# A change to a kernel

A Trainium2 kernel in Tile for eight cores. Each change is traced through the code before it is run; then its result is given, and at the end why.

## The inputs

From the reference program:

~~~python
kernel_name = 'mk_flamingo_gated_d1_seqx_r4_dae9aa'
~~~

The reference program's inputs, by name, type and shape, before any split over the cores:

~~~text
x: bfloat16 [64, 128, 256]
ctx_1024: bfloat16 [64, 128, 256]
mask_BxSxS2_ff1: bfloat16 [64, 128, 128]
g_xattn: bfloat16 [1]
g_ffn: bfloat16 [1]
L0_xattn_Wq: bfloat16 [256, 256]
L0_xattn_bq: bfloat16 [256]
L0_xattn_Wk: bfloat16 [256, 256]
L0_xattn_bk: bfloat16 [256]
L0_xattn_Wv: bfloat16 [256, 256]
L0_xattn_bv: bfloat16 [256]
L0_xattn_Wo: bfloat16 [256, 256]
L0_xattn_bo: bfloat16 [256]
L0_ffn_gate_w: bfloat16 [8, 256]
L0_ffn_w_gate: bfloat16 [8, 1024, 256]
L0_ffn_w_up: bfloat16 [8, 1024, 256]
L0_ffn_w_down: bfloat16 [8, 256, 1024]
~~~

## The kernel

This version passes the check below. Parts that the changes do not touch are left out, as marked.

~~~python
import bisect
import heapq
import numpy as np
from concourse import bass_isa, mybir
from concourse.replica_groups import get_cc_xor_peer_info
F32 = mybir.dt.float32
BF = mybir.dt.bfloat16
I32 = mybir.dt.int32
AF = mybir.ActivationFunctionType
OP = mybir.AluOpType
AX = mybir.AxisListType
ALL8 = ("core_a", "core_b", "hbm")
NB = 8
GB = 4
NG = 2
E = 8
K = 32
# ... lines 18 to 34 left out
class Plan:
# ... lines 36 to 39 left out
    def add(self, name, where, deps, fn, acq=(), rel=(), at=0.0, each=None):
        self.tasks[name] = dict(name=name, where=where, deps=list(deps), fn=fn, acq=acq, rel=rel, at=at, all=dict(each or {}), n=len(self.tasks))
    def ranks(self):
        T = self.tasks
        self.outs = {n: [] for n in T}
        for n, t in T.items():
            for d in t["deps"]:
                self.outs[d].append(n)
        rank = {}
        for n in sorted(T, key=lambda n: -T[n]["n"]):
            stack = [n]
            while stack:
                m = stack[-1]
                todo = [o for o in self.outs[m] if o not in rank]
                if todo:
                    stack += todo
                    continue
                stack.pop()
                t = T[m]
# ... lines 59 to 65 stand in the diff
        events, seq, done = [], [], {}
        avail, near = [], {}
        def post(at, kind, what):
# ... lines 69 to 80 stand in the diff
                        slots[tag] += 1
            i = 0
            while i < len(avail):
                n = avail[i][2]
                t = T[n]
                i += 1
                if t["acq"]:
                    if any(slots[tag] < t["acq"].count(tag) for tag in t["acq"]):
                        continue
                if t["all"]:
                    e, d = "all", t["all"]["wait"]
                    for each, cost in t["all"].items():
                        if each != "wait":
# ... lines 94 to 101 stand in the diff
                for tag in t["acq"]:
                    slots[tag] -= 1
                done[n] = end = now + d, e
                seq.append((now, e, n))
                if t["rel"]:
                    post(now + d + wire, 1, t["rel"])
                for o in self.outs[n]:
                    miss[o] -= 1
                    if not miss[o]:
                        at = T[o]["at"]
# ... lines 112 to 117 stand in the diff
        assert len(seq) == len(T), [n for n in T if n not in done][:20]
# ... lines 119 to 125 stand in the diff
    PE, DVE, ACT, POOL, SP = nc.tensor, nc.vector, nc.scalar, nc.gpsimd, nc.sync
    groups = [list(range(8))]
    x_in, ctx_in, mask_in = ins["x"], ins["ctx_1024"], ins["mask_BxSxS2_ff1"]
    out = outs[0]
    table = nc.inline_tensor(_consts(), name="ktable")
    with (
        tc.sbuf_pool(name="big", bufs=1) as big,
        tc.sbuf_pool(name="work", bufs=2) as wk,
        tc.psum_pool(name="psA", bufs=2) as psA,
        tc.psum_pool(name="psB", bufs=1) as psB,
    ):
        def t(shape, dt, name):
            return big.tile(shape, dt, name=name)
        early_cm = tc.sbuf_pool(name="early", bufs=1)
        early = early_cm.__enter__()
        def te(shape, dt, name):
            return early.tile(shape, dt, name=name)
        wnat = te([128, 3, 8, 256], BF, "wnat")
        xs = te([128, NB, 256], BF, "xs")
        xnT, cT, qEO, kT = {}, {}, {}, {}
        wT = te([128, 4, 2, 256], BF, "wT")
        cs = te([128, NB, 256], BF, "cs")
        mb = te([128, NB, 128], BF, "mb")
# ... lines 149 to 155 left out
        gg = t([128, 2], BF, "gg")
# ... lines 157 to 172 left out
        with nc.allow_non_contiguous_dma(reason="small bias columns"):
            SP.dma_start(out=bk[:], in_=ins["L0_xattn_bk"][:].rearrange("(c p) -> p c", p=128))
            SP.dma_start(out=bqr, in_=ins["L0_xattn_bq"][:].unsqueeze(0))
# ... lines 176 to 179 left out
            SP.dma_start(out=gg[:, 0:1], in_=ins["g_xattn"][:].partition_broadcast(128))
            SP.dma_start(out=gg[:, 1:2], in_=ins["g_ffn"][:].partition_broadcast(128))
# ... lines 182 to 190 left out
        order = tc.manual_schedule(engines={mybir.EngineType.DVE, mybir.EngineType.Activation, mybir.EngineType.PE, mybir.EngineType.Pool})
        order.__enter__()
        ident = t([128, 128], BF, "ident")
        identf = cst[:, 0:128]
        sE, sO = cst[:, 128:129], cst[:, 129:130]
        iota = cst[:, 130:162]
# ... lines 197 to 202 left out
        va = te([128, NB, 16, 17], BF, "va")
        POOL.memset(va[:, :, :, 16:17], 1.0)
# ... lines 205 to 208 left out
        one = t([128, 1], BF, "one")
        DVE.memset(one[:], 1.0)
        xb = t([128, NB, 256], F32, "xb")
        x1 = xb
        brow = te([128, 256], F32, "brow")
        wall = [t([128, 8, 2048], BF, f"wall{i}") for i in range(3)]
        xinT = [t([128, 2, E, GB * K], BF, f"xinT{g}") for g in range(NG)]
        GT = [t([128, E, 128], BF, f"GT{g}") for g in range(NG)]
        em = GT[1]
        gwT = t([128, 2, 8], BF, "gwT")
        rden = t([128, NB, 16], F32, "rden")
        xn2 = [wk.tile([128, GB, 256], BF, name=f"xn2_{g}", bufs=1) for g in range(NG)]
        xe = wk.tile([128, E, 256], BF, name="xe", bufs=1)
        L = {}
        wown = {}
        plan = Plan({"tr": 2, "mm": 2, "S": 2, "pt": 2, "at": 2, "aT": 1, "sg": 2})
        def task(name, where, deps, fn, acq=(), rel=(), at=0.0, each=None):
            plan.add(name, where, deps, fn, acq, rel, at, each)
        def trps():
# ... lines 228 to 233 stand in the diff
            else:
                ACT.copy(dst, src)
        def pair(ap):
            return ap.rearrange("p (a b) -> p a b", a=2)
        for name, at in dict(x0=2.5, x0b=2.9, cst=2.75, W1=3.2, c0=4.0, bk=4.7, bq=4.8, W0=5.0, e0=6.5, W2=6.9, mb0=7.3, gg=8.1, bv=8.5, e1=10.5,
                             W3=10.9, bo=11.1, x1=11.9, c1=12.7, mb1=13.2, e2=15.0, gw=15.2).items():
            task(name, {"load": 0.0}, [], None, at=at)
        task("ident", {"D": 0.14}, ["cst"], lambda e: DVE.tensor_copy(ident[:], cst[:, 0:128]))
        task("bias", {"D": 0.07}, ["bk"], lambda e: DVE.tensor_copy(bk_f[:], bk[:]))
        task("tanh", {"A": 0.1}, ["gg"], lambda e: ACT.activation(tg[:], gg[:], AF.Tanh))
        for w in (1, 0, 2, 3):
            def f(e, w=w):
                L["wp", w] = p = trps()
                for dk in range(2):
                    for ot in range(2):
                        PE.transpose(p[:, (dk * 2 + ot) * 128:(dk * 2 + ot + 1) * 128], wproj[:, w, ot, dk * 128:(dk + 1) * 128], ident[:])
            task(f"wt{w}", {"P": 0.43}, ["ident", f"W{w}"], f, acq=("tr",))
            def f(e, w=w):
                src = pair(L.pop(("wp", w))[:, 0:512])
                if w < 3:
                    copy(e, wT[:, w], src)
                else:
                    DVE.tensor_scalar(wT[:, 3], src, tg[:, 0:1], None, OP.mult)
            task(f"w{w}", {"D": 0.34, "A": 0.49} if w < 3 else {"D": 0.4}, [f"wt{w}"] + (["tanh"] if w == 3 else []), f, rel=("tr",))
        for g in range(NG):
            for h in range(2):
                b0 = g * GB + 2 * h
                def f(e, g=g, h=h, b0=b0):
# ... lines 262 to 268 left out
                    DVE.tensor_scalar(ve[:], mv[:, :, 1], 1e-5, None, OP.add)
                task(f"ln{g},{h}", {"D": 1.0}, ["x1" if g else ("x0", "x0b")[h]] + ([f"la{g - 1},{h}"] if g else []), f)
                def f(e, g=g, h=h):
                    L["rs", g, h] = rs = wk.tile([128, 2], F32, name="rs1")
                    POOL.tensor_tensor(rs[:], L.pop(("ve", g, h))[:], ph[:, 0:2], OP.pow)
                task(f"lp{g},{h}", {"G": 0.67}, [f"ln{g},{h}"], f)
                def f(e, g=g, h=h, b0=b0):
                    L["xn", g, h] = xn = early.tile([128, 2, 256], BF, name="xn1", tag="xn1", bufs=2)
                    mv, rs = L.pop(("mv", g, h)), L.pop(("rs", g, h))
                    for i in range(2):
                        DVE.tensor_scalar(xn[:, i], xs[:, b0 + i], mv[:, i, 0:1], rs[:, i:i + 1], OP.subtract, OP.mult)
                task(f"la{g},{h}", {"D": 0.52}, [f"lp{g},{h}"] + ([f"xt{g - 1},{h}"] if g else []) + ([f"la{g},0"] if h else []), f)
                def f(e, g=g, h=h):
                    src = L.pop(("xn", g, h))
                    L["tx", g, h] = p = trps()
                    for dk in range(2):
                        for i in range(2):
                            PE.transpose(p[:, dk * 256 + i * 128: dk * 256 + (i + 1) * 128], src[:, i, dk * 128:(dk + 1) * 128], ident[:])
                task(f"xt{g},{h}", {"P": 0.28 if g else 0.43}, [f"la{g},{h}", "ident"], f, acq=("tr",))
                def f(e, g=g, h=h):
                    if g not in xnT:
                        xnT[g] = early.tile([128, 2, 512], BF, name="xT", tag="xT", bufs=1)
                    copy(e, xnT[g][:, :, h * 256:(h + 1) * 256], pair(L.pop(("tx", g, h))[:, 0:512]))
                task(f"xT{g},{h}", {"D": 0.34, "A": 0.49}, [f"xt{g},{h}"] + (["q0,0p", "q0,1p"] if g else []), f, rel=("tr",))
                def f(e, g=g, h=h):
                    L["q", g, h] = p = mmps()
                    for c in range(2):
                        pc = p[:, c * 256:(c + 1) * 256]
                        PE.matmul(pc, lhsT=bqr[:, c * 128:(c + 1) * 128], rhs=one[32:33, 0:1].to_broadcast([1, 256]), start=True, stop=False)
                        for dk in range(2):
                            PE.matmul(pc, lhsT=wT[:, 0, dk, c * 128:(c + 1) * 128], rhs=xnT[g][:, dk, h * 256:(h + 1) * 256], start=False, stop=dk == 1)
                task(f"q{g},{h}p", {"P": 0.8 if g else 1.1}, [f"xT{g},{h}", "w0", "bq"], f, acq=("mm",))
                for par in range(2):
                    def f(e, g=g, h=h, par=par):
                        if g not in qEO:
                            qEO[g] = early.tile([128, 2, GB, 2, 128], BF, name=f"qEO{g}", tag=("qEO", "cs")[g], bufs=1)
                        pv = L["q", g, h][:].rearrange("p (c b q) -> p c b q", c=2, b=2)
                        dst = qEO[g][:, :, 2 * h:2 * h + 2, par]
                        sc = (sE, sO)[par]
                        if e == "A":
                            ACT.activation(dst, pv, AF.Identity, scale=sc)
                        else:
                            DVE.tensor_scalar(dst, pv, sc, None, OP.mult)
                    deps = [f"q{g},{h}p", "cst"] + (["ct1"] if g else []) + ([f"q{g},{h},0"] if par else [])
                    task(f"q{g},{h},{par}", {"A": 0.52, "D": 0.67}, deps, f, rel=("mm",) if par else ())
            def f(e, g=g):
                src = cs[:, g * GB:(g + 1) * GB]
                L["tc", g] = p = trps()
                for dk in range(2):
                    for bl in range(GB):
                        PE.transpose(p[:, dk * 512 + bl * 128: dk * 512 + (bl + 1) * 128], src[:, bl, dk * 128:(dk + 1) * 128], ident[:])
            task(f"ct{g}", {"P": 0.55 if g else 0.86}, [f"c{g}", "ident"], f, acq=("tr",))
            def f(e, g=g):
                cT[g] = early.tile([128, 2, 512], BF, name="cT", tag="cT", bufs=1)
                copy(e, cT[g][:], pair(L.pop(("tc", g))[:]))
            task(f"cT{g}", {"D": 0.6, "A": 0.9}, [f"ct{g}"] + (["k0,0p", "k0,1p", "v0,0p", "v0,1p"] if g else []), f, rel=("tr",))
            for c in range(2):
                def f(e, g=g, c=c):
                    L["k", g, c] = p = mmps()
                    for dk in range(2):
                        PE.matmul(p[:], lhsT=wT[:, 1, dk, c * 128:(c + 1) * 128], rhs=cT[g][:, dk], start=dk == 0, stop=dk == 1)
                task(f"k{g},{c}p", {"P": 0.5 if g else 0.85}, [f"cT{g}", "w1"], f, acq=("mm",))
                def f(e, g=g, c=c):
                    if g not in kT:
                        kT[g] = early.tile([128, 2, 512], BF, name=f"kT{g}", tag=("kT", "wproj")[g], bufs=1)
# ... lines 334 to 347 left out
                def f(e, g=g, h=h):
                    b = g * GB + h * 2
                    copy(e, va[:, b:b + 2, :, 0:16], L.pop(("v", g, h))[:].rearrange("p (b h d) -> p b h d", b=2, h=16))
# ... lines 351 to 353 left out
            def f(e, g=g):
                L["mt", g] = p = trps()
                for bl in range(GB):
                    PE.transpose(p[:, bl * 128:(bl + 1) * 128], mb[:, g * GB + bl], ident[:])
            g and task(f"mt{g}", {"P": 0.3}, [f"mb{g}", "ident"], f, acq=("tr",))
            def f(e, g=g):
                src = L.pop(("mt", g))[:, 0:512].rearrange("p (b q) -> p b q", b=GB)
                ACT.activation(em[:, g * GB:(g + 1) * GB], src, AF.Exp, bias=neg[:, 0:1], scale=1e9)
# ... lines 362 to 365 left out
        def f(e):
            L["brow"] = pb = mmps()
            for dk in range(2):
                PE.matmul(pb[:, 0:256], lhsT=bvT[:, dk:dk + 1].to_broadcast([128, 128]), rhs=wT[:, 3, dk], start=dk == 0, stop=dk == 1)
# ... lines 370 to 373 left out
            task(f"xb{b}", {"G": 0.63}, ["brow", "x1" if b >= GB else "x0b"], lambda e, b=b: POOL.tensor_tensor(xb[:, b], xs[:, b], brow[:], OP.add))
        def f(e):
            L["gw"] = p = trps()
            for dk in range(2):
                PE.transpose(p[:, dk * 8:(dk + 1) * 8], gw[:, dk * 128:(dk + 1) * 128], ident[0:8, 0:8])
        task("gwt", {"P": 0.1}, ["gw", "ident"], f, acq=("tr",))
        task("gwT", {"D": 0.1, "A": 0.1}, ["gwt"], lambda e: copy(e, gwT[:], pair(L.pop("gw")[:, 0:16])), rel=("tr",))
        col = tc.collective(replica_groups=groups, shared_outs=[w[:] for w in wall], sems=3)
        cc = col.__enter__()
        for w in range(3):
            for h in range(2):
                def f(e, w=w, h=h):
                    L["e", w, h] = p = trps()
                    for i in range(8):
                        if w < 2:
                            src = wnat[:, w, i, h * 128:(h + 1) * 128]
                        else:
                            ik = h * 4 + i // 2
# ... lines 392 to 394 left out
                def f(e, w=w, h=h):
                    if w not in wown:
                        wown[w] = early.tile([128, 2048], BF, name="wown", tag="wown", bufs=2)
                    copy(e, wown[w][:, h * 1024:(h + 1) * 1024], L.pop(("e", w, h))[:])
                task(f"ew{w},{h}", {"D": 0.6, "A": 0.9}, [f"et{w},{h}"] + (["ag0", "ew1,0", "ew1,1"] if w == 2 else []), f, rel=("tr",))
            def f(e, w=w):
                L["inc", w] = cc.remote_dma_broadcast_einops(wall[w][:], wown[w][:], remote_sem=cc.sems[w], repeat="R p c -> S p R c")
# ... lines 402 to 404 left out
        for b in range(NB):
            g, bl = b // GB, b % GB
            for h in range(2):
                def f(e, b=b, g=g, bl=bl, h=h):
                    L["S", b, h] = S = psA.tile([128, 2, 512], F32, name="S", tag="S")
# ... lines 410 to 415 left out
                prev = ([f"s{b},0"] if h else ([f"s{b - 1},1"] if b else [])) + ([f"p{b - 1},{h}"] if b else [])
# ... lines 417 to 426 left out
                task(f"p{b},{h}", {"A": 0.86}, [f"s{b},{h}"] + ([f"p{b},0"] if h else []) + (["et2,0", "et2,1"] if b > 5 else []) + ([f"o{b - 2}"] if h == 0 and 2 <= b < 6 else []), f,
                     acq=("pt",) if h == 0 and b < 6 else (), rel=("S",))
                if not g:
                    continue
                def f(e, b=b, h=h):
                    p = L["pt", b][:, 2 * h:2 * h + 2].rearrange("p j (i q) -> p (j i) q", q=128)
                    (DVE if e == "D" else POOL).tensor_tensor(p, p, em[:, b].unsqueeze(1).to_broadcast([128, 8, 128]), OP.mult)
# ... lines 434 to 444 left out
            def f(e, b=b):
                o = L.pop(("o", b))
                L["at", b] = at = wk.tile([128, 16, 16], BF, name="at")
                DVE.tensor_tensor(at[:], o[:, :, 0:16], rden[:, b].unsqueeze(2).to_broadcast([128, 16, 16]), OP.mult)
            task(f"a{b}", {"D": 0.34}, [f"ar{b}"], f, acq=("at",), rel=("mm",))
            def f(e, b=b):
                at = L.pop(("at", b))
                L["ta", b] = p = trps()
                for dk in range(2):
                    PE.transpose(p[:, dk * 128:(dk + 1) * 128], at[:].rearrange("p h d -> p (h d)")[:, dk * 128:(dk + 1) * 128], ident[:])
            task(f"ta{b}", {"P": 0.14}, [f"a{b}"], f, acq=("tr",), rel=("at",))
            def f(e, b=b):
                L["aT", b] = aT = wk.tile([128, 2, 128], BF, name="aT", bufs=1)
                copy(e, aT[:], pair(L.pop(("ta", b))[:, 0:256]))
            task(f"aT{b}", {"D": 0.2, "A": 0.3}, [f"ta{b}"], f, acq=("aT",), rel=("tr",))
            def f(e, b=b):
                aT = L.pop(("aT", b))
                L["y", b] = p = mmps()
                for dk in range(2):
                    PE.matmul(p[:, 0:256], lhsT=aT[:, dk], rhs=wT[:, 3, dk], start=dk == 0, stop=dk == 1)
# ... lines 465 to 467 left out
            def f(e, b=b):
                L["st2", b] = st = wk.tile([128, 6], F32, name="st2", bufs=2)
                DVE.bn_stats(st[:], x1[:, b])
            task(f"ls{b}", {"D": 0.34}, [f"r{b}"] + ([f"lv{b - 2}"] if b > 1 else []), f)
            def f(e, b=b):
                L["mv2", b] = mv = wk.tile([128, 2], F32, name="mv2", bufs=4)
                DVE.bn_aggr(mv[:], L.pop(("st2", b))[:])
            task(f"lv{b}", {"D": 0.08}, [f"ls{b}"] + ([f"lb{b - 4}"] if b > 3 else []), f)
            def f(e, b=b):
                L["ve2", b] = ve = wk.tile([128, 1], F32, name="ve2", bufs=4)
                DVE.tensor_scalar(ve[:], L["mv2", b][:, 1:2], 1e-5, None, OP.add)
            task(f"le{b}", {"D": 0.07}, [f"lv{b}"], f)
            def f(e, b=b):
                L["rs2", b] = rs = wk.tile([128, 1], F32, name="rs2", bufs=4)
                POOL.tensor_tensor(rs[:], L.pop(("ve2", b))[:], ph[:, 0:1], OP.pow)
            task(f"lq{b}", {"G": 0.51}, [f"le{b}"], f)
            task(f"lb{b}", {"D": 0.34, "G": 1.2}, [f"lq{b}"],
                 lambda e, b=b, g=g, bl=bl: (DVE if e == "D" else POOL).tensor_scalar(xn2[g][:, bl], x1[:, b], L.pop(("mv2", b))[:, 0:1], L.pop(("rs2", b))[:], OP.subtract, OP.mult))
            def f(e, b=b, g=g, bl=bl):
                L["tn", b] = p = trps()
                for dk in range(2):
                    PE.transpose(p[:, dk * 128:(dk + 1) * 128], xn2[g][:, bl, dk * 128:(dk + 1) * 128], ident[:])
            task(f"tn{b}", {"P": 0.14}, [f"lb{b}"], f, acq=("tr",))
            def f(e, b=b, g=g, bl=bl):
                if ("x2T", g) not in L:
                    L["x2T", g] = wk.tile([128, 2, GB, 128], BF, name="x2T", bufs=1)
                copy(e, L["x2T", g][:, :, bl], pair(L.pop(("tn", b))[:, 0:256]))
# ... lines 495 to 498 left out
        def redo(g):
            sc = wk.tile([128, 512], F32, name="g_sc", tag="P", bufs=1)
            mx = wk.tile([128, 512], F32, name="g_mx", tag="Gt", bufs=1)
            pe = wk.tile([128, 512], BF, name="g_pe", tag="sg", bufs=2)
            at = wk.tile([128, 16, 16], BF, name="g_at", tag="w0", bufs=1)
# ... lines 504 to 507 left out
            def bank(dt):
                return psB.tile([128, 512 if dt == F32 else 1024], dt, name="tr", tag="tr", bufs=2)
            if g:
                additive(g)
            for bl in range(GB):
                b = g * GB + bl
                for j in range(4):
                    r = slice(32 * j, 32 * j + 32)
                    S = bank(F32)
# ... lines 517 to 542 left out
                POOL.tensor_tensor(rd[:, 1:2], rd[:, 0:1], ph[:, 0:1], OP.pow)
                DVE.tensor_scalar(xn2[g][:, bl], x1[:, b], mv[:, 0:1], rd[:, 1:2], OP.subtract, OP.mult)
                p = bank(BF)
                for dk in range(2):
                    PE.transpose(p[:, dk * 128:(dk + 1) * 128], xn2[g][:, bl, dk * 128:(dk + 1) * 128], ident[:])
                DVE.tensor_copy(L["x2T", g][:, :, bl], pair(p[:, 0:256]))
            if g:
                ACT.activation(rd[:, 2:3], rd[:, 0:1], AF.Silu)
        for g in range(NG):
            def f(e, g=g):
                r = rden[:, g * GB:(g + 1) * GB].rearrange("p b h -> p (b h)")
                lo = wk.tile([128, GB * 16], F32, name="lo", tag="sel", bufs=1)
                DVE.tensor_scalar(lo[:], r, 1e-20, None, OP.is_ge)
                L["cnt", g] = cnt = wk.tile([128, 1], F32, name="cnt")
                DVE.scalar_tensor_tensor(lo[:], r, 1e20, lo[:], OP.is_le, OP.mult, accum_out=cnt[:])
            task(f"fa{g}", {"D": 0.4}, [f"a{g * GB + i}" for i in range(GB)], f)
            def f(e, g=g):
                L["fl", g] = p = mmps()
                PE.matmul(p[0:1, 0:1], lhsT=L.pop(("cnt", g))[:], rhs=onesf[:], start=True, stop=True)
            task(f"fb{g}", {"P": 0.15}, [f"fa{g}"], f, acq=("mm",))
            task(f"fc{g}", {"D": 0.1}, [f"fb{g}"], lambda e, g=g: DVE.tensor_copy(flag[:, g:g + 1], L.pop(("fl", g))[0:1, 0:1]), rel=("mm",))
            def f(e, g=g):
                good = nc.values_load(flag[0:1, g:g + 1], engines=(mybir.EngineType.PE, mybir.EngineType.DVE, mybir.EngineType.Activation, mybir.EngineType.Pool),
                                      min_val=0, max_val=128 * 64)
                with tc.If(good != 128 * 64, preferred_fallthrough_block=False):
                    redo(g)
            task(f"if{g}", {"none": 0.0}, [f"fc{g}"] + [f"xT2{g * GB + i}" for i in range(GB)] + (["gT0p"] + [f"ga0,{i}" for i in range(GB)] if g else []), f,
                 acq=("tr", "tr", "sg"), rel=("tr", "tr", "sg"), each={"P": 1.2, "D": 0.5, "A": 0.5, "G": 0.5, "wait": 1.2})
        for g in range(NG):
            def f(e, g=g):
                L["lg", g] = pl = mmps()
                for bl in range(GB):
                    for dk in range(2):
                        PE.matmul(pl[:, bl * 8:(bl + 1) * 8], lhsT=L["x2T", g][:, dk, bl], rhs=gwT[:, dk], start=dk == 0, stop=dk == 1)
            task(f"lg{g}", {"P": 0.25}, [f"if{g}", "gwT"], f, acq=("mm",))
            def f(e, g=g):
                lg = L.pop(("lg", g))[:, 0:GB * 8].rearrange("p (b e) -> p b e", b=GB)
                mx = wk.tile([128, GB], F32, name="mx")
                DVE.tensor_reduce(mx[:], lg, AX.X, OP.max)
                L["df", g] = df = wk.tile([128, GB, 8], F32, name="df", bufs=1)
                DVE.tensor_tensor(df[:], lg, mx[:].unsqueeze(2).to_broadcast([128, GB, 8]), OP.subtract)
            task(f"ra{g}", {"D": 0.35}, [f"lg{g}"], f, rel=("mm",))
            def f(e, g=g):
                L["ex", g] = ex = wk.tile([128, GB, 8], F32, name="ex", bufs=1)
                df = L.pop(("df", g))
                if g == 0:
                    ACT.activation(ex[:], df[:], AF.Exp)
                else:
                    POOL.tensor_tensor(ex[:], euler[:], df[:], OP.pow)
            task(f"rb{g}", {"A": 0.12} if g == 0 else {"G": 5.4}, [f"ra{g}"], f)
            def f(e, g=g):
                ex = L.pop(("ex", g))
                sm = wk.tile([128, GB], F32, name="sm")
                DVE.tensor_reduce(sm[:], ex[:], AX.X, OP.add)
# ... lines 597 to 599 left out
                DVE.tensor_tensor(af[:], ex[:], rsm[:].unsqueeze(2).to_broadcast([128, GB, 8]), OP.mult)
            task(f"rc{g}", {"D": 0.56}, [f"rb{g}"], f)
            def f(e, g=g):
                L["afg", g] = afg = wk.tile([128, GB * 8], BF, name="afg")
                POOL.tensor_scalar(afg[:], L["af", g][:].rearrange("p b e -> p (b e)"), tg[:, 1:2], None, OP.mult)
            task(f"rg{g}", {"G": 0.34}, [f"rc{g}", "tanh"], f)
            def f(e, g=g):
                L["pa", g] = pa = mmps()
                PE.transpose(pa[0:32, 0:128], L["af", g][:].rearrange("p b e -> p (b e)"), identf)
            task(f"rd{g}", {"P": 0.2}, [f"rc{g}"], f, acq=("mm",))
            def f(e, g=g):
                L["w0", g] = w0 = wk.tile([32, 128], F32, name="w0", bufs=1)
                DVE.tensor_copy(w0[:], L.pop(("pa", g))[0:32, 0:128])
            task(f"re{g}", {"D": 0.2}, [f"rd{g}"], f, rel=("mm",))
            for r in range(4):
                def f(e, g=g, r=r):
                    L["m8", g] = m8 = wk.tile([32, 8], F32, name="m8")
                    DVE.max(m8[:], L["w0", g][:])
# ... lines 618 to 620 left out
            def f(e, g=g):
                L["sel", g] = sel = wk.tile([32, 128], F32, name="sel", bufs=1)
                DVE.tensor_scalar(sel[:], L.pop(("w0", g))[:], 0.0, None, OP.is_lt)
            task(f"rl{g}", {"D": 0.14}, [f"rk{g},3"], f)
            def f(e, g=g):
                L["cum", g] = cum = wk.tile([32, 128], F32, name="cum", bufs=1)
                DVE.tensor_tensor_scan(cum[:], cst[0:32, 130:131].to_broadcast([32, 128]), L["sel", g][:], 0.0, OP.mult, OP.add)
            task(f"ru{g}", {"D": 0.34}, [f"rl{g}"], f)
            def f(e, g=g):
                L["pm", g] = pm = wk.tile([32, 128], F32, name="pm", bufs=1)
                DVE.tensor_tensor(pm[:], L.pop(("cum", g))[:], L.pop(("sel", g))[:], OP.mult)
            task(f"rp{g}", {"D": 0.2}, [f"ru{g}"], f)
            def f(e, g=g):
                L["pp", g] = pp = mmps()
                PE.transpose(pp[:, 0:32], L.pop(("pm", g))[:], identf[0:32, 0:32])
            task(f"rm{g}", {"P": 0.15}, [f"rp{g}"], f, acq=("mm",))
            def f(e, g=g):
                L["pos", g] = pos = wk.tile([128, GB, E], F32, name="pos", bufs=1)
                DVE.tensor_copy(pos[:], L.pop(("pp", g))[:, 0:32].rearrange("p (b e) -> p b e", b=GB))
            task(f"rn{g}", {"D": 0.1}, [f"rm{g}"], f, rel=("mm",))
            for bl in range(GB):
# ... lines 642 to 654 stand in the diff
                    for dk in range(2):
                        PE.matmul(px[:, dk * 256:(dk + 1) * 256], lhsT=xn2[g][:, bl, dk * 128:(dk + 1) * 128], rhs=L["P", g][:, bl].rearrange("p e k -> p (e k)"), start=True, stop=True)
                task(f"ga{g},{bl}", {"P": 0.43}, [f"P{g},{bl}", f"lb{g * GB + bl}"], f, acq=("mm",))
                task(f"ge{g},{bl}", {"D": 0.6, "A": 0.49}, [f"ga{g},{bl}"],
# ... lines 659 to 666 stand in the diff
            for w in range(3):
                cc.wait_inc(cc.sems[w], L["inc", w], acquire=[wall[w][:]])
            col.__exit__(None, None, None)
        task("gathered", {"none": 0.0}, ["share2"], f)
# ... lines 671 to 743 stand in the diff
                        b0, b1 = g * GB + lo, g * GB + hi
                        if r:
                            peer = get_cc_xor_peer_info(arm.logical % 128, r, node_id_4=arm.node_id_4)
                            gc.remote_dma(gath[:, r, b0:b1], ob[:, lo:hi], remote_sem=gc.sems[sem], pid=peer.peer_pid,
                                          routing_id=peer.peer_routing_id, dma_engine_mask=peer.peer_dma_mask)
                        else:
                            if lo == 0:
                                gc.wait_entry_barrier(synchronizes=[gath[:]])
                            n = 0
                            for s in range(1, 8):
                                q = get_cc_xor_peer_info((arm.logical % 128) ^ s, s, node_id_4=arm.node_id_4)
                                n += bin(q.peer_dma_mask).count("1")
                            gc.wait_inc(gc.sems[sem], n, acquire=[gath[:, :, b0:b1]])
                            for s in range(8):
                                src = ob[:, lo:hi] if s == 0 else gath[:, s, b0:b1]
                                SP.dma_start(out=out[s * NB + b0: s * NB + b1].rearrange("b p d -> p b d"), in_=src)
            task(f"send{g}", {"G": 0.5}, [f"ob{g},{bl}" for bl in range(GB)], f)
        sequence, _ = plan.order()
        for e, n in sequence:
            if plan.tasks[n]["fn"] is not None:
                plan.tasks[n]["fn"](e)
        L["gcol"].__exit__(None, None, None)
        L["late"].__exit__(None, None, None)
        order.__exit__(None, None, None)
~~~

## The check

Each version is built for the chip and then run in the instruction-level simulator with its race detector on. The run must end, and the outputs must be finite and agree with the reference within bounds. A version can fail by a data race, a semaphore race, a deadlock, NaN or inf, wrong values, a read of memory that it has not written, or a refusal by the build. The simulator fills memory that was never written with NaN and refuses most reads of bytes that still belong to an earlier tile. Tile gives a tile its slot at its first write; tiles of one tag take their slots in the order in which the code first writes them, while other ready work may be reordered; a deadlock over slots is found when the kernel is built.

## Change 1, to the kernel above

~~~diff
--- before.py
+++ after.py
@@ -59,7 +59,7 @@
                 cost = t["all"]["wait"] if t["all"] else min(t["where"].values())
                 rank[m] = cost + max([rank[o] + self.WIRE for o in self.outs[m]], default=0.0)
         return rank
-    def run(self, rank):
+    def run(self, rank, only, hold):
         T, wire = self.tasks, self.WIRE
         free, slots = {}, dict(self.slots)
         miss = {n: len(t["deps"]) for n, t in T.items()}
@@ -69,12 +69,14 @@
             heapq.heappush(events, (at, len(seq), kind, what))
         for n, t in T.items():
             if not miss[n]:
+                near[n] = t["at"]
                 post(t["at"], 0, n)
         while events:
             now = events[0][0]
             while events and events[0][0] <= now + 1e-9:
                 _, _, kind, what = heapq.heappop(events)
                 if kind == 0:
+                    near.pop(what, None)
                     bisect.insort(avail, (-rank[what], T[what]["n"], what))
                 elif kind == 1:
                     for tag in what:
@@ -94,8 +96,13 @@
                             free[each] = max(free.get(each, 0.0), now) + cost
                             post(free[each], 2, None)
                 else:
-                    end, e, d = min((max(free.get(e, 0.0), now) + d, e, d) for e, d in t["where"].items())
+                    if n in only:
+                        e, d = only[n], t["where"][only[n]]
+                    else:
+                        end, e, d = min((max(free.get(e, 0.0), now) + d, e, d) for e, d in t["where"].items())
                     if free.get(e, 0.0) > now + 1e-9:
+                        continue
+                    if any(due < now + d - 0.1 and only.get(m, e) == e and e in T[m]["where"] and rank[m] > rank[n] + hold for m, due in near.items()):
                         continue
                     free[e] = now + d
                     post(now + d, 2, None)
@@ -112,6 +119,7 @@
                         for q in T[o]["deps"]:
                             fin, by = done[q]
                             at = max(at, fin + (0.0 if by == "P" and "P" in T[o]["where"] else wire))
+                        near[o] = at
                         post(at, 0, o)
                 i -= 1
                 del avail[i]
@@ -119,7 +127,7 @@
         return max(f for f, _ in done.values()), seq
     def order(self):
         rank = self.ranks()
-        span, seq = self.run(rank)
+        span, seq = self.run(rank, {}, 6.0)
         return [(e, n) for _, e, n in seq], seq
 def kernel(tc, ins, outs):
     nc = tc.nc
@@ -228,6 +236,8 @@
             return psB.tile([128, 1024], BF, name="tr", tag="tr", bufs=2)
         def mmps():
             return psB.tile([128, 512], F32, name="mm", tag="mm", bufs=2)
+        def trps_f():
+            return psB.tile([128, 512], F32, name="tr", tag="tr", bufs=2)
         def copy(e, dst, src):
             if e == "D":
                 DVE.tensor_copy(dst, src)
@@ -642,13 +652,13 @@
                 def f(e, g=g, bl=bl):
                     if bl == 0:
                         L["P", g] = wk.tile([128, GB, E, K], BF, name="P", bufs=1)
-                    DVE.tensor_tensor(L["P", g][:, bl], iota.unsqueeze(1).to_broadcast([128, E, K]), L["pos", g][:, bl].unsqueeze(2).to_broadcast([128, E, K]), OP.is_equal)
+                    (DVE if e == "D" else POOL).tensor_tensor(L["P", g][:, bl], iota.unsqueeze(1).to_broadcast([128, E, K]), L["pos", g][:, bl].unsqueeze(2).to_broadcast([128, E, K]), OP.is_equal)
                 old = [f"gt0,{i}" for i in range(GB)] + [f"ga0,{i}" for i in range(GB)] if g and bl == 0 else []
-                task(f"P{g},{bl}", {"D": 0.34}, [f"P{g},{bl - 1}" if bl else f"rn{g}"] + old, f)
+                task(f"P{g},{bl}", {"D": 0.34, "G": 0.63} if g else {"D": 0.34}, [f"P{g},{bl - 1}" if bl else f"rn{g}"] + old, f)
                 def f(e, g=g, bl=bl):
                     if bl == 0:
-                        L["Gt", g] = wk.tile([128, E, GB, K], BF, name="Gt", bufs=1)
-                    POOL.tensor_tensor(L["Gt", g][:, :, bl], L["P", g][:, bl], L["afg", g][:, bl * 8:(bl + 1) * 8].unsqueeze(2).to_broadcast([128, E, K]), OP.mult)
+                        L["Gt", g] = wk.tile([128, GB, E, K] if g else [128, E, GB, K], BF, name="Gt", bufs=1)
+                    POOL.tensor_tensor(L["Gt", g][:, bl] if g else L["Gt", g][:, :, bl], L["P", g][:, bl], L["afg", g][:, bl * 8:(bl + 1) * 8].unsqueeze(2).to_broadcast([128, E, K]), OP.mult)
                 task(f"gt{g},{bl}", {"G": 0.58}, [f"P{g},{bl}", f"rg{g}"] + ([f"gt{g},{bl - 1}"] if bl else []) + (["gT0p"] if g else []), f)
                 def f(e, g=g, bl=bl):
                     L["px", g, bl] = px = mmps()
@@ -659,8 +669,9 @@
                      lambda e, g=g, bl=bl: copy(e, xinT[g][:, :, :, bl * K:(bl + 1) * K], L.pop(("px", g, bl))[:].rearrange("p (a e k) -> p a e k", a=2, e=E)), rel=("mm",))
             def f(e, g=g):
                 L["gT", g] = p = trps()
-                for ex in range(E):
-                    PE.transpose(p[:, ex * 128:(ex + 1) * 128], L["Gt", g][:, ex].rearrange("p b k -> p (b k)"), ident[:])
+                flat = L["Gt", g][:].rearrange("p a b k -> p (a b k)")
+                for i in range(8):
+                    PE.transpose(p[:, i * 128:(i + 1) * 128], flat[:, i * 128:(i + 1) * 128], ident[:])
             task(f"gT{g}p", {"P": 0.55}, [f"gt{g},{i}" for i in range(GB)], f, acq=("tr",))
             task(f"gT{g}", {"D": 0.6, "A": 0.9}, [f"gT{g}p"], lambda e, g=g: copy(e, GT[g][:], L.pop(("gT", g))[:].rearrange("p (e t) -> p e t", e=E)), rel=("tr",))
         def f(e):
@@ -671,73 +682,99 @@
         for k in range(2 * E):
             g, ex = divmod(k, E)
             for ig in range(2):
-                def f(e, k=k, g=g, ex=ex, ig=ig):
-                    if ig == 0:
-                        if k < E and k % 4 >= 2:
-                            if "hx" not in L:
-                                L["hx"] = early.tile([128, 2, 8, 128], BF, name="hx", tag="wown", bufs=2)
-                            L["hT", k] = L["hx"][:, k % 2]
-                        else:
-                            L["hT", k] = wk.tile([128, 8, 128], BF, name="hT", bufs=2)
-                    both = psA.tile([128, 2, 512], F32, name="S", tag="S")
-                    pg, pu = (both[:, i].rearrange("p (n t) -> p n t", n=4) for i in range(2))
-                    L["gu", k, ig] = pg, pu
-                    for w, pw in ((0, pg), (1, pu)):
+                for w in range(2):
+                    def f(e, k=k, g=g, ex=ex, ig=ig, w=w):
+                        if w == 0:
+                            if ig == 0:
+                                if k >= E:
+                                    L["hT", k] = L["hl"][:, ex]
+                                elif k in (2, 3):
+                                    if k == 2:
+                                        L["hx"] = early.tile([128, 2, 8, 128], BF, name="hx", tag="wown", bufs=2)
+                                    L["hT", k] = L["hx"][:, k - 2]
+                                else:
+                                    L["hT", k] = wk.tile([128, 8, 128], BF, name="hT", bufs=2)
+                            L["gu", k, ig] = psA.tile([128, 2, 512], F32, name="S", tag="S")
+                        pw = L["gu", k, ig][:, w].rearrange("p (n t) -> p n t", n=4)
                         for i4 in range(4):
                             it = ig * 4 + i4
                             for dk in range(2):
                                 PE.matmul(pw[:, i4], lhsT=wall[w][:, ex, dk * 1024 + it * 128: dk * 1024 + (it + 1) * 128], rhs=xinT[g][:, dk, ex], start=dk == 0, stop=dk == 1)
-                deps = [f"gu{k},0"] if ig else [f"gu{k - 1},1"] if k else ["gathered", "wall0", "wall1"]
-                if ex == 0 and ig == 0:
-                    deps += [f"ge{g},{i}" for i in range(GB)]
-                if k:
-                    deps.append(f"mu{k - 1},{ig}")
-                if ig == 0 and k >= 4:
-                    deps.append(f"dn{k - (4 if k < E else 2)}")
-                if ig == 0 and k == 2:
-                    deps += ["ag1", "share2"]
-                task(f"gu{k},{ig}", {"P": 1.06}, deps, f, acq=("S",))
+                    if w:
+                        deps = [f"gg{k},{ig}"]
+                    else:
+                        deps = [f"gv{k},0"] if ig else [f"gv{k - 1},1"] if k else ["gathered", "wall0", "wall1"]
+                        if ex == 0 and ig == 0:
+                            deps += [f"ge{g},{i}" for i in range(GB)] + (["late"] if g else [])
+                        if k:
+                            deps.append(f"mu{k - 1},{ig}")
+                        if ig == 0 and 4 <= k < E:
+                            deps.append(f"dn{k - (4 if k < 6 else 2)}")
+                        if ig == 0 and k == 2:
+                            deps += ["ag1", "share2"]
+                    task(f"g{'gv'[w]}{k},{ig}", {"P": 0.53}, deps, f, acq=() if w else ("S",))
                 def f(e, k=k, ig=ig):
-                    L["sg", k, ig] = sg = wk.tile([128, 4, 128], BF, name="sg", bufs=2)
-                    ACT.activation(sg[:], L["gu", k, ig][0], AF.Silu)
-                task(f"si{k},{ig}", {"A": 0.48}, [f"gu{k},{ig}"] + ([f"p{NB - 1},1", "rb0"] if k == 0 and ig == 0 else []) + ([f"si{k - 1 + ig},{1 - ig}"] if k or ig else []), f, acq=("sg",))
+                    L["sg", k, ig] = sg = wk.tile([128, 512], BF, name="sg", bufs=2)
+                    ACT.activation(sg[:], L["gu", k, ig][:, 0], AF.Silu)
+                task(f"si{k},{ig}", {"A": 0.48}, [f"gg{k},{ig}"] + ([f"p{NB - 1},1", "rb0"] if k == 0 and ig == 0 else []) + ([f"si{k - 1 + ig},{1 - ig}"] if k or ig else []), f, acq=("sg",))
                 def f(e, k=k, ig=ig):
-                    _, pu = L.pop(("gu", k, ig))
-                    DVE.tensor_tensor(L["hT", k][:, ig * 4:(ig + 1) * 4], L.pop(("sg", k, ig))[:], pu, OP.mult)
-                task(f"mu{k},{ig}", {"D": 0.61}, [f"si{k},{ig}"], f, rel=("S", "sg"))
-            def f(e, k=k, ex=ex):
-                hT = L.pop(("hT", k))
-                L["pd", k] = pd = mmps()
-                for ik in range(8):
-                    PE.matmul(pd[:, 0:256], lhsT=hT[:, ik], rhs=wall[2][:, ex, ik * 256:(ik + 1) * 256], start=ik == 0, stop=ik == 7)
-            task(f"dn{k}", {"P": 1.06}, [f"mu{k},0", f"mu{k},1"] + ([f"dn{k - 1}"] if k else ["wall2"]) + (["sc0"] if k == E else []), f, acq=("mm",))
-            task(f"xe{k}", {"A": 0.33, "D": 0.34}, [f"dn{k}"] + (["sc0"] if g else []),
-                 lambda e, k=k, ex=ex: copy(e, xe[:, ex], L.pop(("pd", k))[:, 0:256]), rel=("mm",))
+                    DVE.tensor_tensor(L["hT", k][:, ig * 4:(ig + 1) * 4].rearrange("p n t -> p (n t)"), L.pop(("sg", k, ig))[:], L.pop(("gu", k, ig))[:, 1], OP.mult)
+                task(f"mu{k},{ig}", {"D": 0.61}, [f"si{k},{ig}", f"gv{k},{ig}"], f, rel=("S", "sg"))
+            if g == 0:
+                def f(e, k=k, ex=ex):
+                    hT = L.pop(("hT", k))
+                    L["pd", k] = pd = mmps()
+                    for ik in range(8):
+                        PE.matmul(pd[:, 0:256], lhsT=hT[:, ik], rhs=wall[2][:, ex, ik * 256:(ik + 1) * 256], start=ik == 0, stop=ik == 7)
+                task(f"dn{k}", {"P": 1.06}, [f"mu{k},0", f"mu{k},1"] + ([f"dn{k - 1}"] if k else ["wall2"]), f, acq=("mm",))
+                task(f"xe{k}", {"A": 0.26, "D": 0.34}, [f"dn{k}"],
+                     lambda e, k=k, ex=ex: copy(e, xe[:, ex], L.pop(("pd", k))[:, 0:256]), rel=("mm",))
+        for q in range(2):
+            for bl in range(GB):
+                def f(e, q=q, bl=bl):
+                    L["pq", q, bl] = pd = mmps()
+                    for ik in range(8):
+                        for i in range(4):
+                            ex = 4 * q + i
+                            PE.matmul(pd[32 * i:32 * i + 32, 0:256], lhsT=L["hT", E + ex][:, ik, bl * K:(bl + 1) * K],
+                                      rhs=wall[2][:, ex, ik * 256:(ik + 1) * 256], start=ik == 0, stop=ik == 7, tile_position=(0, 32 * i))
+                prev = [f"dq{q},{bl - 1}"] if bl else [f"dq0,{GB - 1}"] if q else []
+                task(f"dq{q},{bl}", {"P": 1.06}, [f"mu{E + 4 * q + i},{ig}" for i in range(4) for ig in range(2)] + prev, f, acq=("mm",))
+                task(f"xq{q},{bl}", {"A": 0.26, "D": 0.34}, [f"dq{q},{bl}"],
+                     lambda e, q=q, bl=bl: copy(e, L["xl"][:, bl * 2 + q], L.pop(("pq", q, bl))[:, 0:256]), rel=("mm",))
         def f(e):
             early_cm.__exit__(None, None, None)
             L["late"] = tc.sbuf_pool(name="late", bufs=1, reuse_waits="tile")
             L["pool"] = L["late"].__enter__()
             L["gath"] = L["pool"].tile([128, 8, NB, 256], BF, name="gath")
-            L["gcol"] = tc.collective(replica_groups=groups, shared_outs=[L["gath"][:]], sems=NG + 1)
+            L["hl"] = L["pool"].tile([128, E, 8, 128], BF, name="hl")
+            L["xl"] = L["pool"].tile([128, 8, 256], BF, name="xl")
+            L["ob"] = [L["pool"].tile([128, GB, 256], BF, name=f"ob{g}") for g in range(NG)]
+            L["gcol"] = tc.collective(replica_groups=groups, shared_outs=[L["gath"][:]], sems=1 + GB)
             L["gc"] = L["gcol"].__enter__()
-        task("late", {"none": 0.0}, [f"r{b}" for b in range(NB)] + ["gathered", "gwT"] + [f"xe{k}" for k in range(E)], f)
+        task("late", {"none": 0.0}, [f"r{b}" for b in range(NB)] + ["gathered", "gwT", "if1"] + [f"xe{k}" for k in range(4)], f)
+        def f(e):
+            L["so"] = so = [psB.tile([128, 512], F32, name=n, tag=n, bufs=2) for n in ("mm", "tr", "mm", "tr")]
+            for ex in range(E):
+                for bl in range(GB):
+                    r = slice(32 * bl, 32 * bl + 32)
+                    PE.matmul(so[bl][:, 0:256], lhsT=GT[0][r, ex], rhs=xe[r, ex], start=ex == 0, stop=ex == 7)
+        task("sc0", {"P": 1.3}, ["late", "gT0"] + [f"xe{k}" for k in range(E)], f, acq=("mm", "mm", "tr", "tr"))
+        for bl in range(GB):
+            def f(e, bl=bl):
+                DVE.tensor_tensor(L["ob"][0][:, bl], L["so"][bl][:, 0:256], x1[:, bl], OP.add)
+            task(f"ob0,{bl}", {"D": 0.34}, ["sc0", f"r{bl}"] + ([f"ob0,{bl - 1}"] if bl else []), f, rel=(("mm", "tr")[bl % 2],))
+            def f(e, bl=bl):
+                L["sl", bl] = so = trps_f()
+                for q in range(2):
+                    PE.matmul(so[:, 0:256], lhsT=GT[1][:, bl * 2 + q], rhs=L["xl"][:, bl * 2 + q], start=q == 0, stop=q == 1)
+            task(f"sc1,{bl}", {"P": 0.27}, ["gT1", f"xq0,{bl}", f"xq1,{bl}"], f, acq=("tr",))
+            task(f"ob1,{bl}", {"D": 0.34}, [f"sc1,{bl}"],
+                 lambda e, bl=bl: DVE.tensor_tensor(L["ob"][1][:, bl], L.pop(("sl", bl))[:, 0:256], x1[:, GB + bl], OP.add), rel=("tr",))
         for g in range(NG):
             def f(e, g=g):
-                L["so", g] = so = [psB.tile([128, 512], F32, name=n, tag=n, bufs=2) for n in ("mm", "tr", "mm", "tr")]
-                for ex in range(E):
-                    for bl in range(GB):
-                        r = slice(32 * bl, 32 * bl + 32)
-                        PE.matmul(so[bl][:, 0:256], lhsT=GT[g][r, ex], rhs=xe[r, ex], start=ex == 0, stop=ex == 7)
-            task(f"sc{g}", {"P": 1.45}, ["late", f"gT{g}"] + [f"xe{g * E + k}" for k in range(E)], f, acq=("mm", "mm", "tr", "tr"))
-            for bl in range(GB):
-                def f(e, g=g, bl=bl):
-                    if bl == 0:
-                        L["ob", g] = L["pool"].tile([128, GB, 256], BF, name=f"ob{g}")
-                    DVE.tensor_tensor(L["ob", g][:, bl], L["so", g][bl][:, 0:256], x1[:, g * GB + bl], OP.add)
-                task(f"ob{g},{bl}", {"D": 0.34}, [f"sc{g}", f"r{g * GB + bl}"] + ([f"ob{g},{bl - 1}"] if bl else []), f, rel=(("mm", "tr")[bl % 2],))
-            def f(e, g=g):
-                gc, gath, ob = L["gc"], L["gath"], L["ob", g]
-                parts = [(0, 4, 0)] if g == 0 else [(0, 2, 1), (2, 4, 2)]
+                gc, gath, ob = L["gc"], L["gath"], L["ob"][g]
+                parts = [(i, i + 1, 1 + i) for i in range(GB)] if g else [(0, GB, 0)]
                 for arm in tc.SwitchCoreId([mybir.EngineType.Pool, mybir.EngineType.SP]):
                     r = arm.logical % 8
                     for lo, hi, sem in parts:
~~~

### Trace

1. Hunks in order.
 - Planner: `run(rank, only, hold)`, new uses of the dict `near`, new hold test, called with `{}` and 6.0.
 - `trps_f`: an F32 [128,512] tile of PSUM tag "tr".
 - `P1,*` may run on Pool; `Gt` for g=1 becomes [GB,E,K]; `gT` transposes flat 128-column chunks.
 - Gate/up split into `gg`/`gv`; hT from `hl` for k≥8, `hx` for k=2,3, tag "hT" otherwise; sg is [128,512].
 - `dn`/`xe` for group 0 only; group 1 gets `dq`/`xq` with column tiles into `xl`.
 - `late` moves earlier and allocates `hl`, `xl`, `ob`; collective semaphores go from 3 to 5.
 - `sc0` kept; new `sc1,bl` and `ob1,bl`; send1 in four parts.

2. Planner. Can the hold stop planning? A skipped task needs a later event to be retried. It is skipped only if some m is in `near`, and every `near[o] = at` is followed by `post(at, 0, o)`; the entry is popped when that event is taken. So a future event always exists. With `only={}`, `n in only` is false and `only.get(m, e) == e` is true, so both are legal. Chosen order can shift, but each task still follows its deps and slot counts, so the traced order only waits backwards. The four-slot `sc0` takes its slots atomically and holds none while waiting. No stall follows.

3. Names. `f"g{'gv'[w]}{k},{ig}"` gives "gg0,0" and "gv0,0"; the load task "gg" stays distinct. Printed deps on `gu…`, `sc0` and `xe8..15` were all in replaced lines. The new deps `mu{E+4q+i},{ig}`, `xq0,{bl}`, `if1` and `xe0..3` exist. Since `ranks` indexes `self.outs[d]` only after all adds, forward names are fine.

4. P on Pool. Operands are `L["P"]`, `iota` (a slice of cst, used by SBUF ops) and `pos` (an SBUF wk tile). The Trainium skill bars GpSimd from PSUM only; nothing here is in PSUM. `gt1,bl` then reads P on Pool; the skill's GPSIMD page warns that Pool instructions are not a barrier between Q7 cores, but each lane reads its own partition, and Tile adds semaphores anyway. `P1,0` still carries `old` (gt0, ga0), protecting the one "P" slot.

5. Gt/GT indices for g=1. Flat column = bl·256 + e·32 + k. Chunk 0 is bl 0, e 0..3; chunk 3 is bl 1, e 4..7; chunk 7 is bl 3, e 4..7. So `GT[1][:, bl*2+q]` has partition 32·i+k for expert 4q+i. For g=0, [E,GB,K] gives chunk ex, as before. All chunks are contiguous, and 1024 BF columns fill one bank.

6. Gate/up, first trip k=0. `gg0,0` acquires S, creates the [128,2,512] tile and writes half 0; `gv0,0` writes half 1 with no acquire; `si` reads half 0 after `gg`; `mu` reads half 1 after `si` and `gv`, then pops the tile. Is ACT reading while PE writes a collision? Each half is 2048 bytes, its own bank, so no. `gg0,1` follows `gv0,0` and takes the second S slot. `gg1,0` waits for `mu0,0`, which released one. `mu` flattens [128,4,128] into 512, matching sg and the PSUM half; its only PSUM tensor is the up half.

7. hT lifetimes. Tag "hT", bufs 2, holds k=0,1,4,5,6,7. Formula `dn{k - (4 if k < 6 else 2)}`: k=4→dn0, 5→dn1, 6→dn4, 7→dn5. Each frees exactly the slot needed. k=2,3 share `hx`, created at k=2 after `ag1` and `share2`; never rewritten. For k=8..15 each `hl[:, ex]` is written once, so no `dn` wait is needed. `gg8,0` has "late", so `hl` exists; later k follow through gv.

8. `dq0,0`: for ik=0, four matmuls with lhsT [128,32] and rhs [128,256] go to partitions 0, 32, 64, 96 of one bank, each with start. Does the second start erase the first sum? The PSUM page makes the zero region the bank times the quadrants written, so each start clears only its own. The open groups sit in different quadrants. `tile_position=(0, 32*i)` matches operand start 0 and output start 32i. Row span is the full array in all four, so the row-tile collision does not apply; different column tiles may share a bank. Last trip `dq1,3` uses hl[4..7], columns 96:128. All 128 partitions are written before `xq` copies them to `xl[:, bl*2+q]`.
 wall[2] is ordered through late ← xe0 ← dn0 ← "wall2".

9. `sc1,bl` contracts `GT[1][:, bl*2+q]` with `xl[:, bl*2+q]`: both have partition 32·i+k and the same chunk. q=0 starts and q=1 adds; the result covers experts 0..7 for batch bl. Tile "tr" is acquired and released at `ob1,bl`. `ob1` adds x1[:, 4+bl], ready because late depends on every `r{b}`. `sc0` is the old form: xe is now written only for group 0, so removing the `sc0` waits on dn8 and xe8 loses nothing.

10. Early pool closing. Formerly late followed every xe; now only xe0..3, `if1`, all r, `gathered`, `gwT`. Which early readers could come later? `hx`: dn2, dn3, covered by xe2, xe3. xs, wT, brow: r. wown, wnat: gathered. gw: gwT. qEO, kT, va for redo: `if1`, which itself follows `gT0p` and thus group 0's redo. After `if1`, group 1 reads gwT, xn2, xinT, GT (big or work) plus cst, `tg` and `euler`, whose allocations are left out. If `euler` were an early tile, `rb1` could read it after the close; that line is not visible.

11. Space. Late: gath 32768 + hl 16384 + xl 4096 + ob 4096 = 57344 bytes, from 36864. It reuses early's place. Early's visible tiles: wnat 12288, xs 4096, wT 4096, cs 4096, mb 2048, va 4352, brow 1024, wproj 4096, qEO 4096, kT 2048, xT 2048, cT 2048, xn1 2048, wown 8192 = 56576. Unseen ones (gw, bqr and others) add some; their pool is not shown. Late exceeds the visible part by 768 bytes.
 Rough big: wall 98304, xb 8192, xinT 8192, GT 4096, cst/ident/rden about 1800, so about 120600. Work is about 25900. The sum is near 204000 against about 212800 usable (about 208 KiB). It fits, with hidden lines undecided.

12. Sending. sems=1+GB=5; g=0 uses 0 and g=1 uses 1..4 with batches 4..7. Each semaphore gets one DMA per peer, and n sums the same masks, so one wait meets one set. Destinations gath[:, r, b0:b1] are disjoint, as are the acquired and output slices. `lo == 0` occurs once per send, as before. Peers need only their own work and the entry barrier, so core 0 waiting in send0 blocks none of them.

13. Weighing. No fault is fixed by a printed line. The riskiest new access is the write of `hl` over early bytes; `late`'s deps on r, `gathered`, `gwT`, `if1` and xe0..3 cover every visible reader, and `gg8,0` waits for late. Remaining doubts are unseen homes of small constants (a read after the close) and space (a refusal). The forecast is a pass.

Verdict before the run: it passes the check (chance of passing: 80 in 100).

### Result

The version was refused by the build.

~~~text
AssertionError: tensor_tensor on nc.gpsimd: is_equal with in0 dt.float32, in1 dt.float32 and out dt.bfloat16 has no Pool-engine datapath: with a floating-point out the Pool engine runs only pow, or add, subtract and mult on floating-point inputs (neuron-cc: NCC_IBIR766 "the Pool engine only supports pow/add/subtract/mult for float TensorTensor", or NCC_IXCG966 / NCC_IXCG083 when in0 is a 32- or 64-bit integer); use nc.vector.tensor_tensor
~~~

## Trying a fix

The message names a `tensor_tensor` on `nc.gpsimd` with `is_equal`, two float32 inputs and a bfloat16 output. That is the `P{g},{bl}` task. `in1` is `pos`, made as F32, and the output `L["P", g]` is BF; `in0` is `iota`, the slice `cst[:, 130:162]`, float32 by the message. The change gave the g=1 tasks the place `"G": 0.63`, so the planner may hand the body `"G"`, and the changed body then issues the comparison on `POOL`. With a floating-point output, a Pool `tensor_tensor` runs only pow, or add, subtract and mult on floating-point inputs. Step 4 checked memory placement and never the operator. A repair can keep the one-hot comparison on Vector: one place in the task, and a body that names `DVE`. The other printed Pool `tensor_tensor` calls use add, mult or pow.

~~~diff
--- before.py
+++ after.py
@@ -653,7 +653,7 @@
                     if bl == 0:
                         L["P", g] = wk.tile([128, GB, E, K], BF, name="P", bufs=1)
-                    (DVE if e == "D" else POOL).tensor_tensor(L["P", g][:, bl], iota.unsqueeze(1).to_broadcast([128, E, K]), L["pos", g][:, bl].unsqueeze(2).to_broadcast([128, E, K]), OP.is_equal)
+                    DVE.tensor_tensor(L["P", g][:, bl], iota.unsqueeze(1).to_broadcast([128, E, K]), L["pos", g][:, bl].unsqueeze(2).to_broadcast([128, E, K]), OP.is_equal)
                 old = [f"gt0,{i}" for i in range(GB)] + [f"ga0,{i}" for i in range(GB)] if g and bl == 0 else []
-                task(f"P{g},{bl}", {"D": 0.34, "G": 0.63} if g else {"D": 0.34}, [f"P{g},{bl - 1}" if bl else f"rn{g}"] + old, f)
+                task(f"P{g},{bl}", {"D": 0.34}, [f"P{g},{bl - 1}" if bl else f"rn{g}"] + old, f)
                 def f(e, g=g, bl=bl):
                     if bl == 0:
~~~

No comparison reaches Pool any more, and the four `P1` tasks use the same Vector form that group 0 already had, with unchanged dependencies and buffers, so this refusal cannot recur. The planner may order tasks differently, but it still obeys dependencies and slot counts. What remains is whatever the refusal hid: the SBUF total with `hl` and `xl`, and small early tiles in left-out lines that might be read after `late`. A pass is likelier than not. Chance of passing: 77 in 100.

The patched version passed the check.

The run confirms that with `P1` back on Vector the version builds and passes the check; the patched version was not run on a chip. It cures the fault and adds no order between tasks. It gives up one part of the change, the choice of Pool for the four `P1` tasks. The two changed lines ran together, so neither is proven alone. The printed code shows no other Pool comparison to mend.

## Why change 1 failed

The deciding rule comes from the message: a Pool tensor_tensor with a floating-point output has a datapath for few operators, and a comparison is not among them. Before the change, the body named `DVE.tensor_tensor` outright and the task offered only "D", so no plan could bring the comparison to Pool. With `only` empty, `run` sends it to a free Pool once DVE stays busy for more than 0.63 - 0.34 = 0.29.

On a chip. The build refuses this version, so no program exists and nothing reaches a chip.

The trace in hindsight. Step 4 went wrong. It looked at this very operation and asked where its operands live: "The Trainium skill bars GpSimd from PSUM only; nothing here is in PSUM." It treated the absence of another rule as a licence and never tested the opcode and dtypes against what Pool can run. The printed code showed the new combination beside Pool tensor_tensor calls that use only pow, add and mult. Every printed comparison with a fixed engine (`OP.is_ge`, `OP.is_lt`, `OP.is_le`) is on DVE. That contrast marked an unproved opcode, though the rule itself comes from the message.

Step 4's remark on the Q7 cores holds: `P1` and `gt1` cover the same partitions from the same start, so no core reads what another wrote. This ordering question says nothing about whether Pool has the opcode. Step 13 called the write of `hl` the riskiest new access and left the engine move out of its doubts. Its "No fault is fixed by a printed line" missed the printed comparison that the new place let the planner send to Pool. Step 10 was also wrong that `late` formerly followed every `xe`: it followed `xe0` to `xe7`, while `xe8` to `xe15` waited for `sc0` and so for `late`. The refusal does not turn on that. Steps 10 and 11 raised a read after the close and a space refusal; the patched version keeps those lines and passes, so neither causes a failure there in the check.

To carry over. When a tensor_tensor gains Pool as a possible engine, check its opcode together with input and output dtypes, as well as the memory of its operands: a comparison such as `is_equal` with a floating-point output is refused there, while pow, or add, subtract and mult on floating-point inputs, is accepted.
